# A change to a kernel

A Trainium2 kernel in raw Bass. Each change is traced through the code before it is run; then its result is given, and at the end why.

## The inputs

From the reference program:

~~~python
kernel_name = 'mk_adj_preln_d2_adj_512_ac8174'
_drawn_inputs = setup_inputs
def setup_inputs(seed: int = 0):
    np.random.seed(seed)
    _w = jnp.asarray
    def _rec_inputs():
        import jax
        import jax.numpy as jnp
        _gk = jax.random.key(seed)
        x = -0.0002928 + 1 * jax.random.normal(jax.random.fold_in(_gk, 1), (3327, 512), jnp.float32)
        _a = jax.random.bernoulli(jax.random.fold_in(_gk, 2), 0.00961827, (3327, 3327))
        _a = jnp.logical_or(_a, jnp.eye(3327, dtype=bool))
        _af = _a.astype(jnp.float32)
        adj = _af
        return x, adj
    x, adj = _rec_inputs()
    def _L0_gnn_setup():
        import jax, jax.numpy as jnp
        import numpy as np
        N = 8192
        F_IN = 512
        F_OUT = 512
        DENSITY = 0.01
        key = jax.random.key(seed)
        k_x, k_adj, k_w, k_b = jax.random.split(key, 4)
        input_features = jax.random.normal(k_x, (N, F_IN), dtype=jnp.float32)
        adj = (jax.random.uniform(k_adj, (N, N)) < DENSITY).astype(jnp.float32)
        idx = jnp.arange(N)
        adj = adj.at[idx, idx].set(1.0)
        W = jax.random.normal(k_w, (F_IN, F_OUT), dtype=jnp.float32) / np.sqrt(F_IN)
        b = jax.random.normal(k_b, (F_OUT,), dtype=jnp.float32) * 0.01
        return {'input_features': input_features, 'adj': adj, 'W': W, 'b': b}
    _L0_gnn_all = _L0_gnn_setup()
    _L0_gnn_in = {k: v for k, v in _L0_gnn_all.items() if k in ('W', 'b', )}
    del _L0_gnn_all
    def _L1_gnn_setup():
        import jax, jax.numpy as jnp
        import numpy as np
        N_HEADS = 4
        N_HIDDEN = 512
        SLOPE = 0.01
        NEG = -1000000000.0
        key = jax.random.key(seed)
        k1, k2, k3, k4 = jax.random.split(key, 4)
        N, F_IN = (8192, 512)
        h = jax.random.normal(k1, (N, F_IN), dtype=jnp.float32)
        W = jax.random.normal(k2, (F_IN, N_HIDDEN * N_HEADS), dtype=jnp.float32) * 0.05
        a = jax.random.normal(k3, (N_HEADS, 2 * N_HIDDEN, 1), dtype=jnp.float32) * 0.05
        adj_mat = jnp.where(jax.random.uniform(k4, (N, N)) < 0.01, 0.0, NEG).astype(jnp.float32)
        return {'h': h, 'adj_mat': adj_mat, 'W': W, 'a': a}
    _L1_gnn_all = _L1_gnn_setup()
    _L1_gnn_in = {k: v for k, v in _L1_gnn_all.items() if k in ('W', 'a', )}
    del _L1_gnn_all
    return {
        "x": x,
        "adj": adj,
        "L0_gnn_W": _L0_gnn_in["W"],
        "L0_gnn_b": _L0_gnn_in["b"],
        "L1_gnn_W": _L1_gnn_in["W"],
        "L1_gnn_a": _L1_gnn_in["a"],
    }
def setup_inputs(seed=0):
    import zlib
    import numpy as np
    out = dict(_drawn_inputs(seed))
    spreads = {}
    factors = {'L0_gnn_b': 6.089, 'L1_gnn_a': 5.031}
    for name, (base, spread) in spreads.items():
        noise = np.random.default_rng([zlib.crc32(name.encode()), seed]).standard_normal(out[name].shape)
        drawn = base * np.exp(spread * noise) if base else spread * noise
        out[name] = jnp.asarray(drawn.astype(out[name].dtype))
    for name, factor in factors.items():
        out[name] = (out[name] * factor).astype(out[name].dtype)
    return out
~~~

## The kernel

This version passes the check below. Parts that the changes do not touch are left out, as marked.

~~~python
from contextlib import ExitStack
import concourse.bass as bass
from concourse import mybir
F32 = mybir.dt.float32
F16 = mybir.dt.float16
ALU = mybir.AluOpType
ACT = mybir.ActivationFunctionType
AX_X = mybir.AxisListType.X
RMAX = bass.bass_isa.ReduceOp.max
N = 3327
P = 128
NT = (N + P - 1) // P
NP = NT * P
LASTP = N - (NT - 1) * P
D = 512
KT = D // P
H = 4
PAIRS = NT // 2
BW = 512
NB = (NP + BW - 1) // BW
FULL = NP // BW
LASTW = NP - FULL * BW
IT = BW // P
EPS = 1e-5
SLOPE = 0.01
HS = 2.0 ** 11
PS = 2.0 ** 15
ZS = 2.0 ** -27
WS = 2.0 ** 15
COEF = 1.0 / (ZS * HS * WS * H)
TINY = 1e-30
LOWEST = -3.0e38
ADJ_RING = 4
A_RING = 2
T_RING = 3
HL_RING = 3
def width(b):
    return BW if not isinstance(b, int) or b < FULL else LASTW
def ring_loop(eng, total, ring, body):
    for slot in range(ring):
        body(slot, slot, 0)
    with eng.Fori(1, total // ring) as turn:
        for slot in range(ring):
            body(turn * ring + slot, slot, turn)
    for slot in range(total % ring):
        body(total // ring * ring + slot, slot, total // ring)
def slot_uses(total, ring, slot):
    return total // ring + (slot < total % ring)
def gnn_kernel(nc, x, adjT, W0, b0, W1, a1, out):
    x1_dram = nc.dram_tensor("x1_dram", (NP, D), F32, kind="Internal").ap()
    rows_dram = nc.dram_tensor("rows_dram", (2 * H + 1, NP), F32, kind="Internal").ap()
    x_t = x.rearrange("(t p) d -> p t d", p=P)
    x1_t = x1_dram.rearrange("(t p) d -> p t d", p=P)
    adj_t = adjT.rearrange("(t p) i -> p t i", p=P)
    with ExitStack() as ctx:
        def sb(name, size, dt):
            return ctx.enter_context(nc.sbuf_tensor(name, [P, size], dt))
        def sem(name):
            return ctx.enter_context(nc.semaphore(name))
        h_reg = sb("h_reg", 2 * NT * D, F16)
        x_reg = sb("x_reg", NT * BW, F32)
        w_reg = sb("w_reg", 2 * KT * H * D, F16)
        ring_reg = sb("ring_reg", 8 * BW, F32)
        z_reg = sb("z_reg", 2 * KT * BW, F16)
        t_reg = sb("t_reg", 2 * T_RING * BW, F32)
        hl_reg = sb("hl_reg", HL_RING * 4 * BW, F16)
        ao_reg = sb("ao_reg", 8 * BW, F32)
        row_reg = sb("row_reg", BW, F32)
# ... lines 69 to 78 stand in the diff
        s0t = z_reg[:].bitcast(F32).rearrange("p (k i) -> p k i", k=KT)
        adj_max = ao_reg[:, 0:NP]
        adj_cnt = hl_reg[:, 0:NP]
        b0_bc = row_reg[:]
        x_ring = t_reg[:].rearrange("p (s u d) -> p s u d", s=3, u=2)
        ln1_stage = ring_reg[:].rearrange("p (s u d) -> p s u d", s=4, u=2)
        ht_ring = hl_reg[:].bitcast(F32).rearrange("p (s k i) -> p s k i", s=6, k=KT)
# ... lines 86 to 92 left out
        ident = sb("ident", P, F32)
        ones32 = sb("ones32", 1, F32)
        ones16 = sb("ones16", 1, F16)
        valid = sb("valid", NT, F32)
        invalid = sb("invalid", 1, F32)
        junk = hl_reg[:, NP:NP + 2 * BW].rearrange("p (u i) -> p u i", u=2)
        credits = sb("credits", 16, F32)
# ... lines 100 to 102 left out
        ve = sb("ve", NT, F32)
        sd = sb("sd", NT, F32)
        y0 = sb("y0", NT, F32)
        y1 = sb("y1", NT, F32)
# ... lines 107 to 113 stand in the diff
        coef0 = sb("coef0", 1, F32)
        degp = sb("degp", NT * NB, F32)
        deg = sb("deg", NT, F32)
# ... lines 117 to 128 left out
        mv3 = mv[:].rearrange("p (t c) -> p t c", c=2)
        bst3 = bst[:].rearrange("p (t c) -> p t c", c=6)
        wa3 = wa[:].rearrange("p (k r) -> p k r", k=KT)
        degp3 = degp[:].rearrange("p (t b) -> p t b", b=NB)
# ... lines 133 to 137 left out
        o_ps = ctx.enter_context(nc.psum_tensor("o_ps", [P, 3, 512], F32))
        c_ps = ctx.enter_context(nc.psum_tensor("c_ps", [P, 512], F32))
        s_var = sem("s_var")
        s_sqrt = sem("s_sqrt")
        s_ln = sem("s_ln")
        dve_step = sem("dve_step")
        steps = [0]
        def link(dve, ins):
# ... lines 146 to 260 stand in the diff
        mx_done = sem("mx_done")
        cnt_done = sem("cnt_done")
        a_ready = sem("a_ready")
        a_pe = sem("a_pe")
        a_act = sem("a_act")
# ... lines 266 to 268 left out
        cnt_sb = sem("cnt_sb")
        o0_done = sem("o0_done")
        o0_out = sem("o0_out")
        MX0 = 2 * (ADJ_RING + 1)
        with nc.Block() as block:
            @block.sync
            def _(sp):
                def load(b, p, slot, turn):
                    W = width(b)
                    g = b * PAIRS + p
                    sp.wait_ge(mx_done, MX0 + 2 * (g - back(slot, turn)) + 2)
                    sp.dma_start(adj_ring[:, slot, :, 0:W],
                                 adj_t[:, bass.ds(p * 2, 2), bass.ds(b * BW, W)]).then_inc(adj_in[slot], 16)
                def back(slot, turn):
# ... lines 283 to 303 stand in the diff
                    g = b * PAIRS + p
                    cols = bass.ds(b * BW, W)
                    dve.wait_ge(adj_in[slot], (b * slot_uses(PAIRS, ADJ_RING, slot) + turn + 1) * 16)
                    dve.wait_ge(a_pe, g + 1)
                    dve.wait_ge(a_act, g * 2 + 2)
                    for u in range(2):
                        nc.vector.tensor_scalar(a_ring[:, g % A_RING, u, 0:W], adj_ring[:, slot, u, 0:W], 0.0,
                                                valid[:, bass.ds(p * 2 + u, 1)], ALU.not_equal,
                                                ALU.mult).then_inc(a_ready, 1)
# ... lines 313 to 320 left out
                def head(b):
                    for p in range(3):
                        pair(b, p, p, 0)
                def rest(b):
                    pair(b, 3, 3, 0)
                    with dve.Fori(1, PAIRS // ADJ_RING) as turn:
                        for slot in range(ADJ_RING):
                            pair(b, turn * ADJ_RING + slot, slot, turn)
                    pair(b, PAIRS - 1, 0, PAIRS // ADJ_RING)
                def evacuate(b):
                    W = width(b)
                    n = W // P
                    dve.wait_ge(cnt_ps, b + 1)
                    nc.vector.tensor_copy(cnt_col[:, 0:n], c_ps[:, 0:n]).then_inc(cnt_sb, 1)
                    dve.wait_ge(cnt_sb, b + 2)
                    for it in range(n):
                        f = b * IT + it
                        dve.wait_ge(o0_done, f + 2)
# ... lines 339 to 353 stand in the diff
                for b in (FULL - 1, FULL):
                    rest(b)
                    if b < FULL:
                        head(b + 1)
# ... lines 358 to 373 stand in the diff
                            act.wait_ge(s0_bank, b * (KT - 1) + k + 1)
                        else:
# ... lines 376 to 389 stand in the diff
                            pe.wait_ge(s0_out, evacuated * KT + k + 1)
                        for u in range(2):
                            for s in range(2):
                                mm = nc.tensor.matmul(
                                    z_ps[:, k, 0:W], h16[:, s, p * 2 + u, k * P:(k + 1) * P],
                                    a_ring[:, g % A_RING, u, 0:W], start=first and u == 0 and s == 0,
                                    stop=last and u == 1 and s == 1)
                        if k == KT - 1:
                            mm.then_inc(a_pe, 1)
                        elif last:
                            mm.then_inc(s0_bank, 1)
                def project(b):
# ... lines 402 to 410 left out
                    for it in range(n):
                        f = b * IT + it
                        pe.wait_ge(o0_out, f + 1)
                        for k in range(KT):
                            mm = nc.tensor.matmul(o_ps[:, it % 2], s0t[:, k, it * P:(it + 1) * P], w0_sb[:, k],
                                                  start=k == 0, stop=k == KT - 1)
# ... lines 417 to 428 stand in the diff
                    pair(b, PAIRS - 1, last=True)
                    if b < FULL:
                        pair(b + 1, 0, first=True, evacuated=b)
# ... lines 432 to 434 left out
        x1_bst = sem("x1_bst")
        s_mv1 = sem("s_mv1")
# ... lines 437 to 439 left out
        st1_ready = sem("st1_ready")
        st1_split = sem("st1_split")
        hi1_done = sem("hi1_done")
        tr_ps = sem("tr_ps")
        tr_sb = sem("tr_sb")
        sd_ps = sem("sd_ps")
# ... lines 446 to 449 left out
        s_uarg = sem("s_uarg")
        s_uexp = sem("s_uexp")
        s_rows = sem("s_rows")
# ... lines 453 to 458 stand in the diff
        row_stage = row_reg[:, 0:2 * P].rearrange("p (a i) -> p a i", a=2)
        with nc.Block() as block:
            @block.sync
            def _(sp):
                def load(p, slot, turn):
                    if not (isinstance(turn, int) and turn == 0):
                        sp.wait_ge(x1_ready, p * 2 - 4)
                    sp.dma_start(x_ring[:, slot], x_t[:, bass.ds(p * 2, 2), :]).then_inc(x_in1[slot], 16)
                def store(p):
                    sp.wait_ge(x1_ready, p * 2 + 2)
                    sp.dma_start(x1_t[:, bass.ds(p * 2, 2), :], xs[:, bass.ds(p * 2, 2)]).then_inc(x1_out, 16)
# ... lines 470 to 478 left out
                sp.wait_ge(rt_sb, 2)
                rows_v = rows_dram.rearrange("r (t i) -> (r t) i", i=P)
                for a in range(2):
                    sp.dma_start(rows_v[a * RH:(a + 1) * RH, :], row_stage[0:RH, a]).then_inc(rows_out, 16)
                sp.wait_ge(rows_out, 32)
                sp.wait_ge(x1_out, 16 * PAIRS)
            @block.gpsimd
            def _(pool):
                pool.wait_ge(s_dmx, 1)
# ... lines 488 to 511 stand in the diff
                        nc.scalar.activation(vv4[:, q, h], dn3[:, h], ACT.Exp, scale=f).then_inc(s_vv, 1)
                act.wait_ge(s_uarg, 2 * H)
                nc.scalar.activation(rows[:, 0:2 * H * NT], rows[:, 0:2 * H * NT], ACT.Exp).then_inc(s_uexp, 1)
                for a in range(2):
                    act.wait_ge(rt_ps, a + 1)
                    nc.scalar.activation(row_stage[0:RH, a], o_ps[0:RH, a, 0:P], ACT.Copy).then_inc(rt_sb, 1)
            @block.tensor
            def _(pe):
                for n, (t0, t1) in enumerate(max_groups):
                    if n >= KT:
                        pe.wait_ge(mt_red, n - KT + 1)
                    for t in range(t0, t1):
                        mm = nc.tensor.transpose(z_ps[:, n % KT, (t - t0) * P:(t - t0 + 1) * P],
                                                 adj_max[:, t * P:(t + 1) * P], ident[:])
                    mm.then_inc(mt_ps, 1)
                def scores(t):
                    pe.wait_ge(tr_sb, t + 1)
                    for k in range(KT):
                        mm = nc.tensor.matmul(c_ps[:, t * 2 * H:(t + 1) * 2 * H], ht_ring[:, t % 6, k], wa3[:, k],
                                              start=k == 0, stop=k == KT - 1)
                    mm.then_inc(sd_ps, 1)
                for t in range(NT):
                    pe.wait_ge(st1_ready, t + 1)
                    if t >= 3:
                        pe.wait_ge(tr_sb, t - 2)
                    for k in range(KT):
                        mm = nc.tensor.transpose(o_ps[:, t % 3, k * P:(k + 1) * P],
                                                 ln1_stage[:, (t // 2) % 4, t % 2, k * P:(k + 1) * P], ident[:])
                    mm.then_inc(tr_ps, 1)
                    if t >= 1:
                        scores(t - 1)
                scores(NT - 1)
                pe.wait_ge(s_rows, 1)
                pe.wait_ge(tr_sb, NT)
                for a in range(2):
                    nc.tensor.transpose(o_ps[0:RH, a, 0:P], rows[:, a * RH:(a + 1) * RH],
                                        ident[:]).then_inc(rt_ps, 1)
            @block.vector
            def _(dve):
# ... lines 551 to 553 left out
                def x1_pair(p, slot, turn):
                    dve.wait_ge(x_in1[slot], (turn + 1) * 16)
                    for u in range(2):
                        t = p * 2 + u
                        nc.vector.scalar_tensor_tensor(out=xs[:, t], in0=xs[:, t], scalar=rdeg[:, bass.ds(t, 1)],
                                                       in1=x_ring[:, slot, u], op0=ALU.mult,
                                                       op1=ALU.add).then_inc(x1_ready, 1)
                    for u in range(2):
# ... lines 562 to 585 stand in the diff
                                        ALU.max).then_inc(s_dmx, 1)
                dve.wait_ge(s_dall, 1)
                for h in range(H):
                    nc.vector.tensor_scalar(dn3[:, h], sdc3[:, :, 2 * h + 1], dall[:, 2 * h + 1:2 * h + 2], None,
                                            ALU.subtract).then_inc(s_dn, 1)
                for h in range(H):
                    link(dve, nc.vector.tensor_scalar(qq[:], sdc3[:, :, 2 * h], dall[:, 2 * h + 1:2 * h + 2], None,
                                                      ALU.add))
                    link(dve, nc.vector.scalar_tensor_tensor(out=lk[:], in0=qq[:], scalar=SLOPE, in1=qq[:],
                                                             op0=ALU.mult, op1=ALU.max))
                    nc.vector.tensor_tensor(rows3[:, 2 * h], qq[:], lk[:], ALU.subtract).then_inc(s_uarg, 1)
                    nc.vector.scalar_tensor_tensor(out=rows3[:, 2 * h + 1], in0=qq[:], scalar=SLOPE, in1=lk[:],
                                                   op0=ALU.mult, op1=ALU.subtract).then_inc(s_uarg, 1)
                    dve.wait_ge(s_uarg, 2 * h + 2)
                dve.wait_ge(s_vv, 2 * H)
                link(dve, nc.vector.tensor_scalar(vv[:].rearrange("p (r t) -> p r t", t=NT)[:, :, NT - 1],
                                                  vv[:].rearrange("p (r t) -> p r t", t=NT)[:, :, NT - 1],
                                                  valid[:, NT - 1:NT], None, ALU.mult))
                dve.wait_ge(s_uexp, 1)
                nc.vector.tensor_scalar(rows[:, 0:2 * H * NT], rows[:, 0:2 * H * NT], PS, None,
                                        ALU.mult).then_inc(s_rows, 1)
# ... lines 607 to 647 left out
        def blocks(eng, body, first=0):
# ... lines 649 to 654 left out
        with nc.Block() as block:
# ... lines 656 to 710 left out
            def _(pool):
                def body(b):
                    for p in range(PAIRS):
                        pool.wait_ge(e_in[p], (b + 1) * 16)
                        pool.wait_ge(mb_in, (b + 1) * 16)
                        nc.gpsimd.tensor_tensor(ticks[:, p:p + 1], ones32[:], ones32[:], ALU.add).then_inc(e_here, 1)
                blocks(pool, body)
# ... lines 718 to 745 left out
                def evacuate(b, h):
                    W = width(b)
                    q = b * H + h
                    act.wait_ge(o_done, o_before(b, h) + 1)
                    for k in range(KT):
                        if k < KT - 1:
                            act.wait_ge(z_bank, q * (KT - 1) + k + 1)
                        else:
                            act.wait_ge(hl_free, (q + 1) * PAIRS + HL_RING)
                        nc.scalar.activation(z16[:, 0, k, 0:W], z_ps[:, k, 0:W], ACT.Copy,
                                             scale=ZS).then_inc(z_hi, 1)
# ... lines 757 to 773 left out
                def body(b):
                    for h in range(H):
                        segment(b, h)
                blocks(act, body, first=1)
            @block.vector
            def _(dve):
# ... lines 780 to 886 left out
                def body(b):
                    for h in range(H):
                        segment(b, h)
                blocks(dve, body, first=1)
            @block.tensor
            def _(pe):
                def pair(b, h, p, first=False, last=False, before=None):
# ... lines 894 to 910 left out
                def project(b, h):
# ... lines 912 to 922 left out
                    for it in range(n):
                        pe.wait_ge(o_out, o_before(b, h) + 2 + (it >= 3))
# ... lines 925 to 931 stand in the diff
                    with pe.Fori(1, PAIRS - 1) as p:
                        pair(b, h, p)
                    pair(b, h, PAIRS - 1, last=True)
# ... lines 935 to 939 left out
                def body(b):
                    for h in range(H):
                        segment(b, h)
# ... lines 943 to 966 left out
~~~

## The check

Each version is built for the chip and then run in the instruction-level simulator with its race detector on. The run must end, and the outputs must be finite and agree with the reference within bounds. A version can fail by a data race, a semaphore race, a deadlock, NaN or inf, wrong values, a read of memory that it has not written, or a refusal by the build. The simulator fills memory that was never written with NaN and refuses most reads of bytes that still belong to an earlier tile. The race detector takes semaphore waits and drains, with what follows from them, as order. Queue order serves between TensorE's matmuls and transposes, except in the row-tile case below; on another engine it does not order a compute instruction's write after an earlier compute instruction's read, whatever the distance. It also counts as data races, when nothing orders them, two engines on one PSUM bank and 32-partition quadrant, reads included; two matmuls from different row tiles of one tiling mode into one bank and quadrant; and two Pool instructions in which different Q7 cores both read or both write the same 16 partitions, the cores being counted from each operand's start partition. A wait on an engine's compute instruction covers its earlier compute instructions. Most reads of SBUF or PSUM bytes last written under another tensor's name are refused, padding included.

## Change 1, to the kernel above

~~~diff
--- before.py
+++ after.py
@@ -69,10 +69,10 @@
         h16 = h_reg[:].rearrange("p (s t d) -> p s t d", s=2, t=NT)
         xs = x_reg[:].rearrange("p (t d) -> p t d", t=NT)
         e_blk = xs
-        w16 = w_reg[:].rearrange("p (s k n) -> p s k n", s=2, k=KT)
-        w_raw = [ring_reg[:, 0:H * D], ring_reg[:, H * D:2 * H * D], z_reg[:].bitcast(F32), t_reg[:, 0:H * D]]
-        a_bc = ao_reg[:].rearrange("p (r c) -> p r c", r=2 * H)
-        ln0_stage = hl_reg[:].bitcast(F32).rearrange("p (s u d) -> p s u d", s=3, u=2)
+        w16 = w_reg[:].rearrange("p (k h s n) -> p k h s n", k=KT, h=H, s=2)
+        w_raw = w_reg[:].bitcast(F32).rearrange("p (k h n) -> p k h n", k=KT, h=H)
+        w_scaled = hl_reg[:, NP + 2 * BW:NP + 4 * BW].bitcast(F32)
+        a_bc = xs[:, 4 * IT:4 * IT + 2 * H]
         adj_ring = ring_reg[:].rearrange("p (s u i) -> p s u i", s=ADJ_RING, u=2)
         a_ring = t_reg[:, 0:2 * BW].bitcast(F16).rearrange("p (s u i) -> p s u i", s=A_RING, u=2)
         w0_sb = t_reg[:, 2 * BW:6 * BW].rearrange("p (k n) -> p k n", k=KT)
@@ -107,7 +107,7 @@
         rs = sb("rs", NT, F32)
         nb = sb("nb", NT, F32)
         wa = sb("wa", KT * 2 * H, F32)
-        wmx = sb("wmx", KT, F32)
+        wmx = ao_reg[:, 4 * BW * 2 - KT * H:]
         wmx1 = sb("wmx1", 1, F32)
         wmax = sb("wmax", 1, F32)
         wsc = sb("wsc", 1, F32)
@@ -146,115 +146,42 @@
             steps[0] += 1
             ins.then_inc(dve_step, 1)
             dve.wait_ge(dve_step, steps[0])
-        def ln_scalars(dve, layer):
-            nc.vector.tensor_scalar(ve[:], mv3[:, :, 1], EPS, None, ALU.add).then_inc(s_var, 1)
-            dve.wait_ge(s_sqrt, layer + 1)
-            link(dve, nc.vector.reciprocal(y0[:], sd[:]))
-            link(dve, nc.vector.tensor_tensor(y1[:], y0[:], y0[:], ALU.mult))
-            link(dve, nc.vector.tensor_tensor(y1[:], y1[:], ve[:], ALU.mult))
-            link(dve, nc.vector.tensor_scalar(y1[:], y1[:], -0.5, 1.5, ALU.mult, ALU.add))
-            link(dve, nc.vector.scalar_tensor_tensor(out=rs[:], in0=y1[:], scalar=HS, in1=y0[:],
+        def ln_stats(dve, t0, t1, written, count):
+            dve.wait_ge(written, t1)
+            for t in range(t0, t1):
+                nc.vector.bn_aggr(mv3[:, t], bst3[:, t]).then_inc(count, 1)
+            dve.wait_ge(count, t1)
+            nc.vector.tensor_scalar(ve[:, t0:t1], mv3[:, t0:t1, 1], EPS, None, ALU.add).then_inc(s_var, 1)
+        def ln_scalars(dve, t0, t1, group):
+            c = slice(t0, t1)
+            dve.wait_ge(s_sqrt, group + 1)
+            link(dve, nc.vector.reciprocal(y0[:, c], sd[:, c]))
+            link(dve, nc.vector.tensor_tensor(y1[:, c], y0[:, c], y0[:, c], ALU.mult))
+            link(dve, nc.vector.tensor_tensor(y1[:, c], y1[:, c], ve[:, c], ALU.mult))
+            link(dve, nc.vector.tensor_scalar(y1[:, c], y1[:, c], -0.5, 1.5, ALU.mult, ALU.add))
+            link(dve, nc.vector.scalar_tensor_tensor(out=rs[:, c], in0=y1[:, c], scalar=HS, in1=y0[:, c],
                                                      op0=ALU.mult, op1=ALU.mult))
-            nc.vector.scalar_tensor_tensor(out=nb[:], in0=mv3[:, :, 0], scalar=-1.0, in1=rs[:],
+            nc.vector.scalar_tensor_tensor(out=nb[:, c], in0=mv3[:, c, 0], scalar=-1.0, in1=rs[:, c],
                                            op0=ALU.mult, op1=ALU.mult).then_inc(s_ln, 1)
-        def ln_sqrt(act, layer):
-            act.wait_ge(s_var, layer + 1)
-            nc.scalar.activation(sd[:], ve[:], ACT.Sqrt).then_inc(s_sqrt, 1)
-        chunks = [(0, 7), (7, 14), (14, 20), (20, NT)]
-        x_in = [sem(f"x_in{c}") for c in range(len(chunks))]
+        def ln_sqrt(act, t0, t1, group):
+            act.wait_ge(s_var, group + 1)
+            nc.scalar.activation(sd[:, t0:t1], ve[:, t0:t1], ACT.Sqrt).then_inc(s_sqrt, 1)
+        groups0 = [(0, 4), (4, 10), (10, 18), (18, NT)]
+        x_in = [sem(f"x_in{c}") for c in range(len(groups0))]
         w_in = [sem(f"w_in{k}") for k in range(KT)]
         a_in = sem("a_in")
         s_bst = sem("s_bst")
         s_mv = sem("s_mv")
         s_const = sem("s_const")
         s_ident0 = sem("s_ident0")
-        stage_ready = sem("stage_ready")
-        hi_done = sem("hi_done")
-        stage_free = sem("stage_free")
+        h0_relu = sem("h0_relu")
+        h0_hi = sem("h0_hi")
+        h0_lo = sem("h0_lo")
+        s_wred = sem("s_wred")
         s_wmx = sem("s_wmx")
         s_wmax = sem("s_wmax")
-        w_scaled = sem("w_scaled")
-        w_hi = sem("w_hi")
-        s_wred = sem("s_wred")
-        with nc.Block() as block:
-            @block.sync
-            def _(sp):
-                for c, (t0, t1) in enumerate(chunks):
-                    sp.dma_start(xs[:, t0:t1, :], x_t[:, t0:t1, :]).then_inc(x_in[c], 16)
-                sp.dma_start(a_bc, a1.rearrange("h (q c) o -> (h q) (c o)", q=2)
-                             .partition_broadcast(P)).then_inc(a_in, 16)
-                for k in range(KT):
-                    sp.dma_start(w_raw[k], W1[k * P:(k + 1) * P, :]).then_inc(w_in[k], 16)
-            @block.gpsimd
-            def _(pool):
-                nc.gpsimd.memset(ident[:], 0.0).then_inc(s_ident0, 1)
-                nc.gpsimd.memset(valid[:], 1.0).then_inc(s_ident0, 1)
-                pool.wait_ge(s_ident0, 2)
-                nc.gpsimd.affine_select(out=ident[:], in_=ident[:], compare_op=ALU.not_equal, fill=1.0,
-                                        base=0, pattern=[[-1, P]], channel_multiplier=1).then_inc(s_const, 1)
-                nc.gpsimd.affine_select(out=valid[:, NT - 1:NT], in_=valid[:, NT - 1:NT],
-                                        compare_op=ALU.is_ge, fill=0.0, base=LASTP - 1, pattern=[[0, 1]],
-                                        channel_multiplier=-1).then_inc(s_const, 1)
-                pool.wait_ge(s_wmx, 1)
-                nc.gpsimd.partition_all_reduce(wmax[:], wmx1[:], P, RMAX).then_inc(s_wmax, 1)
-            @block.scalar
-            def _(act):
-                ln_sqrt(act, 0)
-                act.wait_ge(s_ln, 1)
-                with act.Fori(0, PAIRS) as p:
-                    act.wait_ge(stage_free, p + 1)
-                    for u in range(2):
-                        t = p * 2 + u
-                        nc.scalar.activation(ln0_stage[:, p % 3, u], xs[:, t], ACT.Relu, bias=nb[:, bass.ds(t, 1)],
-                                             scale=rs[:, bass.ds(t, 1)]).then_inc(stage_ready, 1)
-                for k in range(KT):
-                    act.wait_ge(w_scaled, k + 1)
-                    nc.scalar.activation(w16[:, 0, k], w_raw[k], ACT.Copy).then_inc(w_hi, 1)
-            @block.vector
-            def _(dve):
-                nc.vector.memset(ones32[:], 1.0)
-                nc.vector.memset(ones16[:], 1.0).then_inc(stage_free, 3)
-                for c, (t0, t1) in enumerate(chunks):
-                    dve.wait_ge(x_in[c], 16)
-                    with dve.Fori(t0, t1) as t:
-                        nc.vector.bn_stats(bst3[:, t], xs[:, t]).then_inc(s_bst, 1)
-                dve.wait_ge(s_bst, NT)
-                for t in range(NT):
-                    nc.vector.bn_aggr(mv3[:, t], bst3[:, t]).then_inc(s_mv, 1)
-                dve.wait_ge(s_mv, NT)
-                ln_scalars(dve, 0)
-                with dve.Fori(0, PAIRS) as p:
-                    dve.wait_ge(stage_ready, p * 2 + 2)
-                    nc.vector.tensor_scalar(h16[:, 0, bass.ds(p * 2, 2)], ln0_stage[:, p % 3], 1.0, None,
-                                            ALU.mult).then_inc(hi_done, 1)
-                    dve.wait_ge(hi_done, p + 1)
-                    nc.vector.tensor_tensor(h16[:, 1, bass.ds(p * 2, 2)], ln0_stage[:, p % 3],
-                                            h16[:, 0, bass.ds(p * 2, 2)], ALU.subtract).then_inc(stage_free, 1)
-                dve.wait_ge(s_const, 2)
-                link(dve, nc.vector.tensor_scalar(invalid[:], valid[:, NT - 1:NT], -1.0, 1.0, ALU.mult, ALU.add))
-                for k in range(KT):
-                    dve.wait_ge(w_in[k], 16)
-                    nc.vector.tensor_reduce(wmx[:, k:k + 1], w_raw[k], AX_X, ALU.max,
-                                            apply_absolute_value=True).then_inc(s_wred, 1)
-                dve.wait_ge(s_wred, KT)
-                nc.vector.tensor_reduce(wmx1[:], wmx[:], AX_X, ALU.max).then_inc(s_wmx, 1)
-                dve.wait_ge(a_in, 16)
-                for k in range(KT):
-                    for r in range(2 * H):
-                        h = r // 2
-                        link(dve, nc.vector.tensor_tensor_reduce(
-                            out=row_reg[:], in0=w_raw[k][:, h * D:(h + 1) * D], in1=a_bc[:, r], scale=1.0,
-                            scalar=0.0, op0=ALU.mult, op1=ALU.add, accum_out=wa3[:, k, r:r + 1]))
-                dve.wait_ge(s_wmax, 1)
-                link(dve, nc.vector.tensor_scalar(wmax[:], wmax[:], TINY, None, ALU.max))
-                link(dve, nc.vector.reciprocal(wsc[:], wmax[:]))
-                link(dve, nc.vector.tensor_scalar(wsc[:], wsc[:], WS, None, ALU.mult))
-                link(dve, nc.vector.tensor_scalar(coef0[:], wmax[:], COEF, None, ALU.mult))
-                for k in range(KT):
-                    nc.vector.tensor_scalar(w_raw[k], w_raw[k], wsc[:], None, ALU.mult).then_inc(w_scaled, 1)
-                for k in range(KT):
-                    dve.wait_ge(w_hi, k + 1)
-                    link(dve, nc.vector.tensor_tensor(w16[:, 1, k], w_raw[k], w16[:, 0, k], ALU.subtract))
+        s_wsc = sem("s_wsc")
+        w_step = sem("w_step")
         adj_in = [sem(f"adj_in{s}") for s in range(ADJ_RING)]
         w0_in = sem("w0_in")
         b0_in = sem("b0_in")
@@ -283,21 +210,61 @@
                     if isinstance(turn, int) and turn == 0:
                         return 1 if slot == 0 else ADJ_RING + 1
                     return ADJ_RING
-                def block_loads(b):
-                    for slot in range(ADJ_RING):
+                def block_loads(b, first=0):
+                    for slot in range(first, ADJ_RING):
                         load(b, slot, slot, 0)
                     with sp.Fori(1, PAIRS // ADJ_RING) as turn:
                         for slot in range(ADJ_RING):
                             load(b, turn * ADJ_RING + slot, slot, turn)
                     load(b, PAIRS - 1, 0, PAIRS // ADJ_RING)
+                for c, (t0, t1) in enumerate(groups0):
+                    sp.dma_start(xs[:, t0:t1, :], x_t[:, t0:t1, :]).then_inc(x_in[c], 16)
+                for slot in range(ADJ_RING):
+                    load(0, slot, slot, 0)
                 sp.dma_start(w0_sb, W0.rearrange("(k p) n -> p k n", p=P)).then_inc(w0_in, 16)
                 sp.dma_start(b0_bc, b0.partition_broadcast(P)).then_inc(b0_in, 16)
-                with sp.Fori(0, FULL) as b:
+                for k in range(KT):
+                    sp.dma_start(w_raw[:, k], W1[k * P:(k + 1) * P, :].rearrange("p (h n) -> p h n", h=H)
+                                 ).then_inc(w_in[k], 16)
+                block_loads(0, first=ADJ_RING)
+                sp.wait_ge(h0_lo, PAIRS)
+                sp.dma_start(a_bc, a1.rearrange("h (q c) o -> (h q) (c o)", q=2)
+                             .partition_broadcast(P)).then_inc(a_in, 16)
+                with sp.Fori(1, FULL) as b:
                     block_loads(b)
                 block_loads(FULL)
+            @block.gpsimd
+            def _(pool):
+                nc.gpsimd.memset(ident[:], 0.0).then_inc(s_ident0, 1)
+                nc.gpsimd.memset(valid[:], 1.0).then_inc(s_ident0, 1)
+                pool.wait_ge(s_ident0, 2)
+                nc.gpsimd.affine_select(out=ident[:], in_=ident[:], compare_op=ALU.not_equal, fill=1.0,
+                                        base=0, pattern=[[-1, P]], channel_multiplier=1).then_inc(s_const, 1)
+                nc.gpsimd.affine_select(out=valid[:, NT - 1:NT], in_=valid[:, NT - 1:NT],
+                                        compare_op=ALU.is_ge, fill=0.0, base=LASTP - 1, pattern=[[0, 1]],
+                                        channel_multiplier=-1).then_inc(s_const, 1)
+                pool.wait_ge(s_wmx, 1)
+                nc.gpsimd.partition_all_reduce(wmax[:], wmx1[:], P, RMAX).then_inc(s_wmax, 1)
+                pool.wait_ge(s_wsc, 1)
+                for n in range(KT * H):
+                    k, h = n // H, n % H
+                    if n > 0:
+                        pool.wait_ge(w_step, 3 * n)
+                    nc.gpsimd.tensor_scalar(w_scaled, w_raw[:, k, h], wsc[:], None, ALU.mult).then_inc(w_step, 1)
+                    pool.wait_ge(w_step, 3 * n + 1)
+                    nc.gpsimd.tensor_copy(w16[:, k, h, 0], w_scaled).then_inc(w_step, 1)
+                    pool.wait_ge(w_step, 3 * n + 2)
+                    nc.gpsimd.tensor_tensor(w16[:, k, h, 1], w_scaled, w16[:, k, h, 0],
+                                            ALU.subtract).then_inc(w_step, 1)
             @block.vector
             def _(dve):
-                link(dve, nc.vector.memset(adj_cnt.bitcast(F32), 0.0))
+                nc.vector.memset(ones32[:], 1.0)
+                nc.vector.memset(ones16[:], 1.0).then_inc(a_pe, A_RING)
+                nc.vector.memset(credits[:, 1:2], 0.0).then_inc(a_act, 2 * A_RING)
+                nc.vector.memset(credits[:, 3:4], 0.0).then_inc(cnt_sb, 1)
+                nc.vector.memset(credits[:, 4:5], 0.0).then_inc(o0_out, 2)
+                nc.vector.memset(credits[:, 5:6], 0.0).then_inc(o0_done, 1)
+                nc.vector.memset(adj_cnt.bitcast(F32), 0.0).then_inc(cnt_done, 1)
                 nc.vector.memset(adj_max, LOWEST).then_inc(mx_done, MX0)
                 def pair(b, p, slot, turn):
                     W = width(b)
@@ -339,15 +306,66 @@
                         nc.vector.scalar_tensor_tensor(out=xs[:, f], in0=b0_bc, scalar=cnt_col[:, it:it + 1],
                                                        in1=o_ps[:, it % 2], op0=ALU.mult,
                                                        op1=ALU.add).then_inc(o0_out, 1)
-                nc.vector.memset(credits[:, 0:1], 0.0).then_inc(a_pe, A_RING)
-                nc.vector.memset(credits[:, 1:2], 0.0).then_inc(a_act, 2 * A_RING)
-                nc.vector.memset(credits[:, 2:3], 0.0).then_inc(cnt_done, 1)
-                nc.vector.memset(credits[:, 3:4], 0.0).then_inc(cnt_sb, 1)
-                nc.vector.memset(credits[:, 4:5], 0.0).then_inc(o0_out, 2)
-                nc.vector.memset(credits[:, 5:6], 0.0).then_inc(o0_done, 1)
+                def stats(c):
+                    t0, t1 = groups0[c]
+                    dve.wait_ge(x_in[c], 16)
+                    for t in range(t0, t1):
+                        nc.vector.bn_stats(bst3[:, t], xs[:, t]).then_inc(s_bst, 1)
+                    ln_stats(dve, t0, t1, s_bst, s_mv)
+                    ln_scalars(dve, t0, t1, c)
+                def first_block(c):
+                    t0, t1 = groups0[c]
+                    for p in range(t0 // 2, t1 // 2):
+                        dve.wait_ge(h0_hi, p + 1)
+                        nc.vector.tensor_tensor(h16[:, 1, 2 * p:2 * p + 2], xs[:, 2 * p:2 * p + 2],
+                                                h16[:, 0, 2 * p:2 * p + 2], ALU.subtract).then_inc(h0_lo, 1)
+                        if p == 0:
+                            dve.wait_ge(s_const, 2)
+                        pair(0, p, p % ADJ_RING, p // ADJ_RING)
+                def w1_chunk(n):
+                    k, h = n // H, n % H
+                    if h == 0:
+                        dve.wait_ge(w_in[k], 16)
+                    nc.vector.tensor_reduce(wmx[:, n:n + 1], w_raw[:, k, h], AX_X, ALU.max,
+                                            apply_absolute_value=True).then_inc(s_wred, 1)
+                    for r in (2 * h, 2 * h + 1):
+                        link(dve, nc.vector.tensor_tensor_reduce(
+                            out=w_scaled, in0=w_raw[:, k, h], in1=a_bc[:, r], scale=1.0, scalar=0.0,
+                            op0=ALU.mult, op1=ALU.add, accum_out=wa3[:, k, r:r + 1]))
+                def w1_scale():
+                    dve.wait_ge(s_wmax, 1)
+                    link(dve, nc.vector.tensor_scalar(wmax[:], wmax[:], TINY, None, ALU.max))
+                    link(dve, nc.vector.reciprocal(wsc[:], wmax[:]))
+                    nc.vector.tensor_scalar(coef0[:], wmax[:], COEF, None, ALU.mult)
+                    link(dve, nc.vector.tensor_scalar(invalid[:], valid[:, NT - 1:NT], -1.0, 1.0, ALU.mult,
+                                                      ALU.add))
+                    nc.vector.tensor_scalar(wsc[:], wsc[:], WS, None, ALU.mult).then_inc(s_wsc, 1)
+                stats(0)
+                stats(1)
+                for c in range(len(groups0)):
+                    first_block(c)
+                    if c + 2 < len(groups0):
+                        stats(c + 2)
                 dve.wait_ge(b0_in, 16)
-                head(0)
-                with dve.Fori(0, FULL - 1) as b:
+                for p in range(3):
+                    pair(1, p, p, 0)
+                evacuate(0)
+                dve.wait_ge(a_in, 16)
+                for p in range(3, PAIRS):
+                    w1_chunk(p - 3)
+                    pair(1, p, p % ADJ_RING, p // ADJ_RING)
+                head(2)
+                evacuate(1)
+                for p in range(PAIRS - 3, KT * H):
+                    w1_chunk(p)
+                dve.wait_ge(s_wred, KT * H)
+                nc.vector.tensor_reduce(wmx1[:], wmx, AX_X, ALU.max).then_inc(s_wmx, 1)
+                for b in (2,):
+                    rest(b)
+                    head(b + 1)
+                    w1_scale()
+                    evacuate(b)
+                with dve.Fori(3, FULL - 1) as b:
                     rest(b)
                     head(b + 1)
                     evacuate(b)
@@ -358,16 +376,27 @@
                     evacuate(b)
             @block.scalar
             def _(act):
-                def block_work(b):
+                def relu(c):
+                    t0, t1 = groups0[c]
+                    act.wait_ge(s_ln, c + 1)
+                    for t in range(t0, t1):
+                        nc.scalar.activation(xs[:, t], xs[:, t], ACT.Relu, bias=nb[:, t:t + 1],
+                                             scale=rs[:, t:t + 1]).then_inc(h0_relu, 1)
+                        if t % 2:
+                            act.wait_ge(h0_relu, t + 1)
+                            nc.scalar.activation(h16[:, 0, t - 1:t + 1], xs[:, t - 1:t + 1],
+                                                 ACT.Copy).then_inc(h0_hi, 1)
+                def degrees(b, p):
                     W = width(b)
                     Wv = W if W == BW else W - (NP - N)
-                    with act.Fori(0, PAIRS) as p:
-                        g = b * PAIRS + p
-                        for u in range(2):
-                            act.wait_ge(a_ready, g * 2 + u + 1)
-                            act.wait_ge(a_act, g * 2 + u + 2 * A_RING - 1)
-                            nc.scalar.activation(junk[:, u, 0:Wv], a_ring[:, g % A_RING, u, 0:Wv], ACT.Copy,
-                                                 accum_out=degp3[:, bass.ds(p * 2 + u, 1), b]).then_inc(a_act, 1)
+                    g = b * PAIRS + p
+                    for u in range(2):
+                        act.wait_ge(a_ready, g * 2 + u + 1)
+                        act.wait_ge(a_act, g * 2 + u + 2 * A_RING - 1)
+                        nc.scalar.activation(junk[:, u, 0:Wv], a_ring[:, g % A_RING, u, 0:Wv], ACT.Copy,
+                                             accum_out=degp3[:, bass.ds(p * 2 + u, 1), b]).then_inc(a_act, 1)
+                def evacuate(b):
+                    W = width(b)
                     act.wait_ge(o0_done, b * IT + 1)
                     for k in range(KT):
                         if k < KT - 1:
@@ -376,14 +405,31 @@
                             act.wait_ge(a_pe, (b + 1) * PAIRS + A_RING)
                         nc.scalar.activation(s0t[:, k, 0:W], z_ps[:, k, 0:W], ACT.Copy,
                                              scale=1.0 / HS).then_inc(s0_out, 1)
-                with act.Fori(0, FULL) as b:
-                    block_work(b)
-                block_work(FULL)
+                for c in range(2):
+                    ln_sqrt(act, *groups0[c], c)
+                    relu(c)
+                for c, (t0, t1) in enumerate(groups0):
+                    if c + 2 < len(groups0):
+                        ln_sqrt(act, *groups0[c + 2], c + 2)
+                    for p in range(t0 // 2, t1 // 2):
+                        degrees(0, p)
+                    if c + 2 < len(groups0):
+                        relu(c + 2)
+                evacuate(0)
+                with act.Fori(1, FULL) as b:
+                    with act.Fori(0, PAIRS) as p:
+                        degrees(b, p)
+                    evacuate(b)
+                with act.Fori(0, PAIRS) as p:
+                    degrees(FULL, p)
+                evacuate(FULL)
             @block.tensor
             def _(pe):
                 def pair(b, p, first=False, last=False, evacuated=None):
                     W = width(b)
                     g = b * PAIRS + p
+                    if isinstance(b, int) and b == 0:
+                        pe.wait_ge(h0_lo, p + 1)
                     pe.wait_ge(a_ready, g * 2 + 2)
                     for k in range(KT):
                         if evacuated is not None:
@@ -417,12 +463,15 @@
                         mm.then_inc(o0_done, 1)
                 pe.wait_ge(w0_in, 16)
                 pair(0, 0, first=True)
-                with pe.Fori(0, FULL - 1) as b:
+                def body(b):
                     with pe.Fori(1, PAIRS - 1) as p:
                         pair(b, p)
                     pair(b, PAIRS - 1, last=True)
                     pair(b + 1, 0, first=True, evacuated=b)
                     project(b)
+                body(0)
+                with pe.Fori(1, FULL - 1) as b:
+                    body(b)
                 for b in (FULL - 1, FULL):
                     with pe.Fori(1, PAIRS - 1) as p:
                         pair(b, p)
@@ -453,6 +502,7 @@
         rt_ps = sem("rt_ps")
         rt_sb = sem("rt_sb")
         rows_out = sem("rows_out")
+        groups1 = [(0, 6), (6, 12), (12, 20), (20, NT)]
         NR = 2 * H + 1
         RH = NR * NT // 2
         max_groups = [(t, min(t + IT, NT)) for t in range(0, NT, IT)]
@@ -488,24 +538,29 @@
                 nc.gpsimd.partition_all_reduce(dall[:], dmx[:], P, RMAX).then_inc(s_dall, 1)
             @block.scalar
             def _(act):
-                ln_sqrt(act, 1)
-                act.wait_ge(s_ln, 2)
-                def relu(t, slot):
-                    nc.scalar.activation(ln1_stage[:, slot, t % 2], xs[:, t], ACT.Relu, bias=nb[:, bass.ds(t, 1)],
-                                         scale=rs[:, bass.ds(t, 1)]).then_inc(st1_ready, 1)
-                for t in range(NT + 1):
-                    if t < NT:
+                def transposed(t):
+                    act.wait_ge(tr_ps, t + 1)
+                    if t >= 6:
+                        act.wait_ge(sd_ps, t - 5)
+                    nc.scalar.activation(ht_ring[:, t % 6], o_ps[:, t % 3]
+                                         .rearrange("p (k i) -> p k i", k=KT), ACT.Copy).then_inc(tr_sb, 1)
+                for c, (t0, t1) in enumerate(groups1):
+                    ln_sqrt(act, t0, t1, len(groups0) + c)
+                    act.wait_ge(s_ln, len(groups0) + c + 1)
+                    for t in range(t0, t1):
                         p = t // 2
                         if t % 2 == 0 and p >= 4:
                             act.wait_ge(st1_split, p - 3)
                             act.wait_ge(tr_ps, 2 * (p - 3))
-                        relu(t, p % 4)
-                    if t > 0:
-                        act.wait_ge(tr_ps, t)
-                        if t > 6:
-                            act.wait_ge(sd_ps, t - 6)
-                        nc.scalar.activation(ht_ring[:, (t - 1) % 6], o_ps[:, (t - 1) % 3]
-                                             .rearrange("p (k i) -> p k i", k=KT), ACT.Copy).then_inc(tr_sb, 1)
+                        nc.scalar.activation(ln1_stage[:, p % 4, t % 2], xs[:, t], ACT.Relu, bias=nb[:, t:t + 1],
+                                             scale=rs[:, t:t + 1]).then_inc(st1_ready, 1)
+                        if t % 2:
+                            act.wait_ge(st1_ready, t + 1)
+                            nc.scalar.activation(h16[:, 0, t - 1:t + 1], ln1_stage[:, p % 4],
+                                                 ACT.Copy).then_inc(hi1_done, 1)
+                        if t > 0:
+                            transposed(t - 1)
+                transposed(NT - 1)
                 for h in range(H):
                     act.wait_ge(s_dn, h + 1)
                     for q, f in ((0, 1.0), (1, SLOPE)):
@@ -562,24 +617,25 @@
                         t = p * 2 + u
                         dve.wait_ge(x1_ready, t + 1)
                         nc.vector.bn_stats(bst3[:, t], xs[:, t]).then_inc(x1_bst, 1)
-                ring_loop(dve, PAIRS, 3, x1_pair)
-                dve.wait_ge(x1_bst, NT)
-                for t in range(NT):
-                    nc.vector.bn_aggr(mv3[:, t], bst3[:, t]).then_inc(s_mv1, 1)
-                dve.wait_ge(s_mv1, NT)
-                ln_scalars(dve, 1)
+                def split(c):
+                    t0, t1 = groups1[c]
+                    for p in range(t0 // 2, t1 // 2):
+                        dve.wait_ge(hi1_done, p + 1)
+                        nc.vector.tensor_tensor(h16[:, 1, 2 * p:2 * p + 2], ln1_stage[:, p % 4],
+                                                h16[:, 0, 2 * p:2 * p + 2], ALU.subtract).then_inc(st1_split, 1)
+                for c, (t0, t1) in enumerate(groups1):
+                    for p in range(t0 // 2, t1 // 2):
+                        x1_pair(p, p % 3, p // 3)
+                    ln_stats(dve, t0, t1, x1_bst, s_mv1)
+                    if c > 0:
+                        split(c - 1)
+                    ln_scalars(dve, t0, t1, len(groups0) + c)
                 for n, (t0, t1) in enumerate(max_groups):
                     dve.wait_ge(mt_ps, n + 1)
                     nc.vector.tensor_reduce(rows3[:, 2 * H, t0:t1],
                                             z_ps[:, n % KT, 0:(t1 - t0) * P].rearrange("p (t i) -> p t i", i=P),
                                             AX_X, ALU.max).then_inc(mt_red, 1)
-                with dve.Fori(0, PAIRS) as p:
-                    dve.wait_ge(st1_ready, p * 2 + 2)
-                    nc.vector.tensor_scalar(h16[:, 0, bass.ds(p * 2, 2)], ln1_stage[:, p % 4], 1.0, None,
-                                            ALU.mult).then_inc(hi1_done, 1)
-                    dve.wait_ge(hi1_done, p + 1)
-                    nc.vector.tensor_tensor(h16[:, 1, bass.ds(p * 2, 2)], ln1_stage[:, p % 4],
-                                            h16[:, 0, bass.ds(p * 2, 2)], ALU.subtract).then_inc(st1_split, 1)
+                split(len(groups1) - 1)
                 dve.wait_ge(sd_ps, NT)
                 link(dve, nc.vector.tensor_scalar(sdc, c_ps[:, 0:NT * 2 * H], 1.0 / HS, None, ALU.mult))
                 nc.vector.tensor_reduce(dmx[:], sdc.rearrange("p (t r) -> p r t", r=2 * H), AX_X,
@@ -925,7 +981,7 @@
                         for k in range(KT):
                             for m, (zs, ws) in enumerate(((0, 0), (0, 1), (1, 0))):
                                 mm = nc.tensor.matmul(o_ps[:, it % 3], z16[:, zs, k, it * P:(it + 1) * P],
-                                                      w16[:, ws, k, h * D:(h + 1) * D], start=k == 0 and m == 0,
+                                                      w16[:, k, h, ws], start=k == 0 and m == 0,
                                                       stop=k == KT - 1 and m == 2)
                         mm.then_inc(o_done, 1)
                 def segment(b, h):
~~~

### Trace

1. The hunks in order.
 - Views: `w16` becomes (k h s n). `w_raw` becomes an F32 view of `w_reg`, `w_scaled` a slice of `hl_reg`, and `a_bc` becomes `xs` tiles 16 to 23. `ln0_stage` goes.
 - `wmx` moves to the tail of `ao_reg`.
 - The first Block is removed. `ln_stats`, `ln_scalars` and `ln_sqrt` work per column group, and `groups0` and the semaphores `h0_relu`, `h0_hi`, `h0_lo`, `s_wsc`, `w_step` appear.
 - Sync in the adjacency Block: x, W1 and `a1` loads join, and block 0 is unrolled. Pool splits W1 there.
 - Vector: credits move, then `stats`, `first_block`, `w1_chunk`, `w1_scale`.
 - Scalar: `relu`, `degrees`, `evacuate`. Tensor: a `h0_lo` wait for block 0.
 - Second phase: `groups1`; the Scalar, Vector and hi/lo split work is done per group.
 - Last Block: the `w16` index follows the new view.

2. Views. With NP = 3328 and BW = 512, `adj_cnt` is `hl_reg` 0:3328, `junk` 3328:4352 and `w_scaled` 4352:5376, inside 6144 elements. That gives 512 F32. `adj_max` is `ao_reg` 0:3328 and `wmx` 4080:4096, so they are disjoint. `w_reg` has 16384 F16, which is 8192 F32 = 4·4·512. Chunk (k,h) covers the same 2048 bytes in both views, under one tensor name. This closes.

3. Does Pool overwrite `w_raw` before its readers finish? Pool waits on `s_wsc`, which Vector increments after every `w1_chunk`. Then come `w_scaled`, the hi half and the lo half, with `w_step` waits 3n, 3n+1 and 3n+2 between them. Those waits cover each write-after-read. Closed.

4. Is `a_bc` safe in `xs` 16:24? Sync waits `h0_lo` for PAIRS = 13. Each `h0_lo` increment follows a `h0_hi` wait, so the Scalar reads are covered as well. The next writers of those tiles are `evacuate(4)` and `evacuate(5)`, after the linked `w1_chunk` reads. Closed.

5. Adjacency loads of block 0. MX0 = 10. Slot 0 waits for 10 + 2·(0−1) + 2 = 10, and slots 1 to 3 wait for 4, 6 and 8. The `adj_max` memset gives 10. Loads 4 to 12 wait for pair g−4. These are issued before the `h0_lo` wait, so pairs 0 to 12 can be fed. Closed.

6. Credits. `ones16` gives `a_pe` 2, and `credits[:, 1:2]` gives `a_act` 2·A_RING = 4. Vector's `dve.wait_ge(a_pe, g + 1)` and `dve.wait_ge(a_act, g * 2 + 2)` mean that pair g needs pair g−2 to have been consumed, which matches a two-slot `a_ring`. `cnt_done`, `cnt_sb`, `o0_out` and `o0_done` get 1, 1, 2 and 1, as before. Closed.

7. The start of layer 0. Vector runs `stats(0)`: `s_var` reaches 1, and it waits `s_sqrt` ≥ 1. Scalar runs `ln_sqrt` for group 0, then `relu(0)` after `s_ln` ≥ 1, then `ln_sqrt` for group 1 after `s_var` ≥ 2. Vector's `stats(1)` supplies that. The in-place `xs` write by `relu` follows `s_ln`, whose increment comes after `bn_stats` on Vector. `h0_relu` orders the Copy behind the Relus. No fault up to here.

8. Do the new Vector and Scalar orders fit the two slots of `a_ring`? `groups0` is (0,4), (4,10), (10,18), (18,26), so the pairs are 0–1, 2–4, 5–8 and 9–12.
 - Vector's order: pairs 0 and 1, `stats(2)`, pairs 2, 3 and 4, `stats(3)`, pairs 5 to 8, and so on.
 - Scalar's order, from its second loop: at c = 0, `ln_sqrt` group 2, `degrees` 0 and 1, `relu(2)`; at c = 1, `ln_sqrt` group 3, `degrees` 2, 3 and 4, `relu(3)`.
 - First trip. Pairs 0 and 1 wait for `a_act` 2 and 4, met by the credits. `stats(2)` brings `s_var` to 3, Scalar answers `s_sqrt` 3, then Vector gives `s_ln` 3. Scalar does `degrees` 0 and 1, so `a_act` = 4 + 4 = 8, then `relu(2)`.
 - Middle trip. Pair 2 waits for `a_act` 6 and pair 3 for 8, both met. PE supplies `a_pe`, since `h0_lo` and `a_ready` are there. Pair 4 waits for 4·2 + 2 = 10.
 - Scalar is by then at `act.wait_ge(s_var, group + 1)` with group = 3, which needs `s_var` ≥ 4.

9. Can either wait be met otherwise? The printed increments of `s_var` are only the one in `ln_stats`. Its fourth comes from `stats(3)`, issued by Vector after `first_block(1)`, which contains pair 4. The printed increments of `a_act` are the credit of 4 and one per `degrees` activation. `degrees(0, 2)` stands behind the stuck `ln_sqrt` on Scalar's in-order stream. So Vector waits at `a_act` ≥ 10 with 8, and Scalar waits at `s_var` ≥ 4 with 3. Lines 313 to 320 of `pair` are left out, but the passing Scalar code waits on `a_act` at `g*2+u+2*A_RING-1`. That value is the exact count of its own earlier activations plus the credit, so no hidden increment fits. Every schedule reaches this cycle.

10. Does an earlier access fault before that point? `valid` is read by pair 0 after `dve.wait_ge(s_const, 2)`. `ve`, `sd`, `rs` and `nb` are written by disjoint column groups and linked. `h16` hi and lo are ordered by `h0_hi` and `h0_lo` before PE reads them. PE's a_ring reads are covered by `a_ready` and `a_pe`. Pool's `tensor_scalar`, `tensor_copy` and `tensor_tensor` all work on SBUF only, and the Trainium skill bars Pool from PSUM alone here (PSUM page). Nothing is found ahead of the cycle.

11. Second phase, briefly. PE first runs seven max groups, and group 4 waits `mt_red` ≥ 1. Vector's `mt_red` reductions now come after the whole `groups1` loop. Scalar at t = 1 of group 0 calls `transposed(0)`, which waits `tr_ps` ≥ 1, and PE issues that transpose only after the max groups. Vector in c = 1 runs `split(0)`, whose second pair waits `hi1_done` ≥ 2, behind Scalar's stalled t = 1. This is a second cycle: PE on Vector, Vector on Scalar, Scalar on PE. It is never reached, because the first comes earlier.

12. The `w16[:, k, h, ws]` read in the last Block has 512 contiguous elements and matches the new view. It closes.

13. Ranking: the cycle between `a_act` ≥ 10 and `s_var` ≥ 4 in block 0 comes first and is certain on every schedule. The `mt_red` cycle stands behind it. No race, bad read or refusal was found earlier, so the run is expected to stop with Vector and Scalar waiting on each other.

Verdict before the run: it deadlocks (chance of passing: 2 in 100).

### Result

The version deadlocked.

~~~text
DeadlockException: Deadlock detected!
simulate(): machine quiescent with 21 timeline(s) still parked — deadlock:
  core 0 I-15545: parked on SemWait { wait: SyncWait { sync_type: semaphore, id: 131, ant_name: Some("mx_done"), wait_mode: sem_ge_reg, wait_value: None, wait_reg: Some("SP_tmp_81") }, receive_overhead_ns: 0 }
  core 0 I-15685: parked on SemWait { wait: SyncWait { sync_type: semaphore, id: 133, ant_name: Some("a_ready"), wait_mode: sem_ge_reg, wait_value: None, wait_reg: Some("PE_tmp_2863") }, receive_overhead_ns: 12 }
  core 0 I-2576: parked on SemWait { wait: SyncWait { sync_type: semaphore, id: 100, ant_name: Some("s_var"), wait_mode: sem_ge_imm, wait_value: Some(4), wait_reg: None }, receive_overhead_ns: 8 }
  core 0 I-400: parked on SemWait { wait: SyncWait { sync_type: semaphore, id: 121, ant_name: Some("s_wmx"), wait_mode: sem_ge_imm, wait_value: Some(1), wait_reg: None }, receive_overhead_ns: 35 }
[cut]
~~~

## Trying a fix

Steps 8 and 9 found it: I-2576 is Scalar's `s_var` wait for 4, placed ahead of the `degrees` that pair 4's `a_act` wait for 10 needs. `degrees` must come first. Step 11's `mt_red` cycle is cured too: the max groups move behind the transposes.

~~~diff
--- before.py
+++ after.py
@@ -410,9 +410,8 @@
                     relu(c)
                 for c, (t0, t1) in enumerate(groups0):
-                    if c + 2 < len(groups0):
-                        ln_sqrt(act, *groups0[c + 2], c + 2)
                     for p in range(t0 // 2, t1 // 2):
                         degrees(0, p)
                     if c + 2 < len(groups0):
+                        ln_sqrt(act, *groups0[c + 2], c + 2)
                         relu(c + 2)
                 evacuate(0)
@@ -573,11 +572,4 @@
             @block.tensor
             def _(pe):
-                for n, (t0, t1) in enumerate(max_groups):
-                    if n >= KT:
-                        pe.wait_ge(mt_red, n - KT + 1)
-                    for t in range(t0, t1):
-                        mm = nc.tensor.transpose(z_ps[:, n % KT, (t - t0) * P:(t - t0 + 1) * P],
-                                                 adj_max[:, t * P:(t + 1) * P], ident[:])
-                    mm.then_inc(mt_ps, 1)
                 def scores(t):
                     pe.wait_ge(tr_sb, t + 1)
@@ -597,4 +589,11 @@
                         scores(t - 1)
                 scores(NT - 1)
+                for n, (t0, t1) in enumerate(max_groups):
+                    if n >= KT:
+                        pe.wait_ge(mt_red, n - KT + 1)
+                    for t in range(t0, t1):
+                        mm = nc.tensor.transpose(z_ps[:, n % KT, (t - t0) * P:(t - t0 + 1) * P],
+                                                 adj_max[:, t * P:(t + 1) * P], ident[:])
+                    mm.then_inc(mt_ps, 1)
                 pe.wait_ge(s_rows, 1)
                 pe.wait_ge(tr_sb, NT)
~~~

`degrees` 2 to 4 now precede the wait for `s_var` 4, and `relu(2)` and `relu(3)` still come before their pairs. In the second phase, PE's transposes need splits only up to 9, and `split(2)` brings 10, so the late max groups meet Vector's reductions before `split(3)`. The risk is a left-out view or wait that relied on the earlier `adj_max` reads, or another hidden fault in this large change. Chance of passing: 77 in 100.

The patched version passed the check.

The pass bears out both moves together: Scalar gets past its group-3 wait and the kernel ends with right outputs. No run tested the `max_groups` hunk alone, so the second cycle stays read from the code; nothing was run on a chip. The patch cures the fault. In the second phase it moves more than that cycle requires: groups 0 to 3 wait for no `mt_red` and could stay in front of the transposes, with only groups 4 to 6 behind.

## Why change 1 failed

The rule comes from the code: a wait is met only by increments already made or still able to be issued, and each engine runs its own stream in order. Before the change the layer 0 statistics were finished in an earlier Block, so Scalar's block 0 work held no `ln_sqrt` between its `degrees`.

The same rule applies to the second phase. There, before the change, the whole `ln_scalars(dve, 1)` and then the `mt_red` reductions came ahead of the Vector split, so no reduction stood behind Scalar's transposed tiles.

A chip would hang too: the Trainium skill's hang page names unsatisfiable semaphore waits as a cause, and nothing here is particular to the checker.

The trace in hindsight. The verdict before the run was right. Step 8, with the order of the printed increments in step 9, decided it. The printed messages show the `s_var` wait; Vector's `a_act` wait is not among the lines shown and is read from the code.

One sentence of step 9 is false: "That value is the exact count of its own earlier activations plus the credit". Before activation (g, u) that sum is 2g + u + 4; the wait `g * 2 + u + 2 * A_RING - 1` is 2g + u + 3, one lower. A wait of this kind also sets only a lower bound, so it could not exclude a hidden increment in the left-out lines. That part was a guess; the parked `s_var` ≥ 4 agrees with it.

Step 10 says that `ve`, `sd`, `rs` and `nb` are "linked". Of these only `rs` goes through `link`; `ve`, `sd` and `nb` are ordered by `s_var`, `s_sqrt` and `s_ln`, so its conclusion is unchanged.

Step 11's second cycle holds in the code, but no run reached it. The patched version does not have it: PE now takes the max groups after the transposes and scores, which need nothing from the Vector reductions.

To carry over. When a preparation step is moved ahead of ring-consuming work on one engine, count the producer's ring credits up to the increment which that step awaits: here pair 4 needed 10 of `a_act` before `s_var` could reach 4.
